# A change to a kernel

A Trainium2 kernel in raw Bass. Each change is traced through the code before it is run; then its result is given, and at the end why.

## The inputs

The reference program's inputs, by name, type and shape:

~~~text
x: float32 [64, 128, 256]
ctx_1024: float32 [64, 128, 256]
_lenS2: int32 [64]
mask_Bx1xSxS2_if1: int32 [64, 1, 128, 128]
L0_xattn_w_q: float32 [256, 256]
L0_xattn_b_q: float32 [256]
L0_xattn_w_k: float32 [256, 256]
L0_xattn_b_k: float32 [256]
L0_xattn_w_v: float32 [256, 256]
L0_xattn_b_v: float32 [256]
L0_xattn_w_o: float32 [256, 256]
L0_xattn_b_o: float32 [256]
L0_ffn_W1: float32 [1024, 256]
L0_ffn_b1: float32 [1024]
L0_ffn_W2: float32 [256, 1024]
L0_ffn_b2: float32 [256]
L1_xattn_W_q: float32 [256, 256]
L1_xattn_W_k: float32 [256, 256]
L1_xattn_W_v: float32 [256, 256]
L1_xattn_W_o: float32 [256, 256]
L1_ffn_W_base: float32 [256, 256]
L1_ffn_b_base: float32 [256]
L1_ffn_Wd1: float32 [8, 256, 64]
L1_ffn_bd1: float32 [8, 64]
L1_ffn_Wd2: float32 [8, 64, 256]
L1_ffn_bd2: float32 [8, 256]
L1_ffn_Wa_down: float32 [8, 256, 64]
L1_ffn_ba_down: float32 [8, 64]
L1_ffn_Wa_up: float32 [8, 64, 256]
L1_ffn_ba_up: float32 [8, 256]
~~~

## The kernel

This version passes the check below. Parts that the changes do not touch are left out, as marked.

~~~python
from contextlib import ExitStack
import numpy as np
import concourse.bass as bass
from concourse import mybir
F32 = mybir.dt.float32
F16 = mybir.dt.float16
BF16 = mybir.dt.bfloat16
I32 = mybir.dt.int32
U32 = mybir.dt.uint32
ALU = mybir.AluOpType
ACT = mybir.ActivationFunctionType
AX = mybir.AxisListType
RADD = bass.bass_isa.ReduceOp.add
P = 128
B = 64
D = 256
KD = D // P
H = 16
HD = D // H
F = 1024
KF = F // P
E = 8
R = 64
CB = 4
NC = 2
IB = CB * NC
ITERS = B // IB
CT = CB * P
AW = KD * R + D + 1
UNITS = 2 * IB
UH = H // 2
PAIRS = H // 2
LAG = 3
EPS = 1e-5
HUGE = 3e38
ROUND = 1.5 * 2.0 ** 23
SCALE = 0.25
FILL = (-4e9, -4e6)
def carry(eng, tally):
    eng.sem_inc(tally, 1)
def part_index(l, c, j, m):
    return ((2 * l + 1 - j) * NC + c) * KD + m
class Signal:
    def __init__(self, sem, per):
        self.sem, self.per = sem, per
    def prime(self, eng):
        eng.sem_inc(self.sem, self.per)
    def done(self, eng, it, n):
        eng.wait_ge(self.sem, it * self.per + (self.per + n + 1))
    def past(self, eng, it, n):
        eng.wait_ge(self.sem, it * self.per + (n + 1))
    def slot(self, eng, it, n, slots):
        if n >= slots:
            self.done(eng, it, n - slots)
        else:
            self.past(eng, it, self.per + n - slots)
def build(nc, x, ctx_in, lens, mask, wq0, bq0, wk0, bk0, wv0, bv0, wo0, bo0, w1t, b1, w2t, b2,
          wq1, wk1, wv1, wo1, w_base, wd1, bd1, wd2, bd2, adapters, out):
    with ExitStack() as ctx:
        def sb(name, shape, dt):
            return ctx.enter_context(nc.sbuf_tensor(name, shape, dt))
        def pb(name, shape):
            return ctx.enter_context(nc.psum_tensor(name, shape, F32))
        def sem(name):
            return ctx.enter_context(nc.semaphore(name))
        wq = [sb(f"wq{l}", [P, KD, D], F32) for l in range(2)]
        wk = [sb(f"wk{l}", [P, KD, D], F32) for l in range(2)]
# ... lines 68 to 90 left out
        ctxT = sb("ctxT", [P, NC, KD, CT], F32)
        bound = sb("bound", [P, 2, IB, P], BF16)
        xn = [sb(f"xn{c}", [P, CB, D], F32) for c in range(NC)]
        xT = [sb(f"xT{c}", [P, KD, CT], F32) for c in range(NC)]
        stats = sb("stats", [P, IB, 6], F32)
        mv = sb("mv", [P, IB, 2], F32)
        veps = sb("veps", [P, IB], F32)
        rstd = sb("rstd", [P, IB], F32)
        packed = sb("packed", [P, NC, 2, 2, KD, CT], F16)
        qst = sb("qst", [P, NC, PAIRS, CT], F16)
        kst = sb("kst", [P, NC, PAIRS, 2, CT], F16)
        v2 = sb("v2", [P, NC, CB, PAIRS, 4, HD], F32)
        sm = sb("sm", [P, 4, UH, P], F32)
        mx = sb("mx", [P, 4, UH], F32)
        pT = sb("pT", [P, 2, UH, P], F32)
        rden = sb("rden", [P, 2, 2 * P], F32)
        attT = sb("attT", [P, 2, 2 * P], F32)
        work = sb("work", [P, 2, 2, CT], F32)
        acc = sb("acc", [P, NC * CB * E], F32)
        lneg = sb("lneg", [1, NC * CB * E], F32)
        lmax = sb("lmax", [1, NC * CB, 8], F32)
        lidx = sb("lidx", [1, NC * CB, 8], U32)
        adapter = sb("adapter", [P, CB, AW], F32)
        dws = adapter[:, :, 0:KD * R].rearrange("p b (k r) -> p b k r", k=KD)
        ups = adapter[0:R + 2, :, KD * R:KD * R + D]
        aT = sb("aT", [R + 2, CT], F32)
        ctx_ld = sm[:, 0:2].rearrange("p s h t -> p (s h t)").rearrange("p (b d) -> p b d", d=D)
        x_ld = sm[:, 2:4].rearrange("p s h t -> p (s h t)").rearrange("p (b d) -> p b d", d=D)
        mask_ld = pT[:, 0].rearrange("p h t -> p (h t)").rearrange("p (b t) -> p b t", t=P).bitcast(I32)
        xs16 = [xT[c][:].rearrange("p k t -> p (k t)").bitcast(F16)
                .rearrange("p (s k t) -> p s k t", s=2, k=KD) for c in range(NC)]
        hh = [qst[:, 0], packed[:, 0].rearrange("p a b k t -> p (a b k) t")]
        hl = [qst[:, 1], packed[:, 1].rearrange("p a b k t -> p (a b k) t")]
        hd = [packed[:, c].rearrange("p a b k t -> p (a b k t)").bitcast(F32)
              .rearrange("p (m t) -> p m t", m=E // 2) for c in range(NC)]
        w1_ld = kst[:, 0].rearrange("p a b t -> p (a b t)").bitcast(F32)[:, 0:KD * F]
        w2_ld = kst[:, 1].rearrange("p a b t -> p (a b t)").bitcast(F32)[:, 0:KF * D]
        S = [pb(f"psS{k}", [P, 1024]) for k in range(2)]
        T = [pb(f"psT{k}", [P, 512]) for k in range(2)]
        V = pb("psV", [P, 512])
        O = pb("psO", [P, 512])
        def signal(name, per):
            return Signal(sem(name), per)
# ... lines 134 to 136 left out
        k_ready = signal("k_ready", 2 * NC)
        v_ready = signal("v_ready", 2 * NC)
        scores_ready = signal("scores_ready", 2 * UNITS)
        probsT_ready = signal("probsT_ready", 4 * UNITS)
        mixed_ready = signal("mixed_ready", 2 * IB)
        oproj_ready = signal("oproj_ready", 2 * IB)
        h_ready = signal("h_ready", KF)
        ffn_ready = signal("ffn_ready", NC)
# ... lines 145 to 148 left out
        up_ready = signal("up_ready", NC)
        ctxT_copied = signal("ctxT_copied", NC)
        xT_copied = signal("xT_copied", 4 * NC)
        qk_high = signal("qk_high", 2 * NC * 2 * KD)
        exp_done = signal("exp_done", 2 * UNITS)
        probsT_copied = signal("probsT_copied", 4 * UNITS)
        h_relu = signal("h_relu", NC * KF)
        hd_relu = signal("hd_relu", NC * E // 2)
        squared = signal("squared", NC * E * CB)
        a_relu = signal("a_relu", NC * CB)
        bound_part = signal("bound_part", 2)
        bound_ready = signal("bound_ready", 2)
        stats_done = signal("stats_done", 4 * IB)
        moments = signal("moments", 4 * IB)
        normed = signal("normed", 4 * IB)
        qk_low = signal("qk_low", 2 * NC * 2 * KD)
# ... lines 165 to 167 left out
        recip_done = signal("recip_done", 2 * IB)
        attT_ready = signal("attT_ready", 2 * IB)
# ... lines 170 to 177 left out
        expert_found = signal("expert_found", NC * CB)
        y_ready = signal("y_ready", NC)
        veps_ready = signal("veps_ready", 4 * NC)
        rstd_ready = signal("rstd_ready", 4 * NC)
        bias_added = signal("bias_added", 2 * NC)
        shifted = signal("shifted", 2 * UNITS)
        STACK = 16 * (4 * 4 + 8 * 4)
        GATHER = 16 * CB
        x_loaded, ctx_loaded, mask_loaded = sem("x_loaded"), sem("ctx_loaded"), sem("mask_loaded")
        stacked = [sem(f"stacked{c}") for c in range(NC)]
        gathered = sem("gathered")
        stored = [sem(f"stored{c}") for c in range(NC)]
        w_loaded, ffn_w_loaded = sem("w_loaded"), sem("ffn_w_loaded")
# ... lines 191 to 193 left out
        quant, staged_free = sem("quant"), sem("staged_free")
# ... lines 195 to 199 left out
        def rows(w):
            return w.rearrange("(k p) n -> p k n", p=P)
        def col(b):
            return b.rearrange("(k p) -> p k", p=P)
        def everywhere(b):
            return b.rearrange("(a n) -> a n", a=1).to_broadcast([P, D])
        WEIGHTS = [(ctx_w[:], rows(src)) for ctx_w, src in (
# ... lines 207 to 216 left out
        N_W = len(WEIGHTS)
        N_ZEROS = 3
        block = ctx.enter_context(nc.Block())
        @block.sync
        def _(sp):
            n_ffn = 0
            for dst, src in ((w1_ld.rearrange("p (k f) -> p k f", k=KD), w1t.rearrange("(k p) f -> p k f", p=P)),
                             (w2_ld.rearrange("p (k d) -> p k d", k=KF), w2t.rearrange("(k p) d -> p k d", p=P))):
                sp.dma_start(dst, src).then_inc(ffn_w_loaded, 16)
                n_ffn += 1
            sp.wait_ge(zeros_set, N_ZEROS)
            with nc.allow_non_contiguous_dma(reason="biases, one or a few for each partition, once"):
                for dst, src in WEIGHTS:
                    sp.dma_start(dst, src).then_inc(w_loaded, 16)
            def load(b0):
                sp.dma_start(ctx_ld, cv[:, bass.ds(b0, IB), :]).then_inc(ctx_loaded, 16)
                sp.dma_start(x_ld, xv[:, bass.ds(b0, IB), :]).then_inc(x_loaded, 16)
                sp.dma_start(mask_ld, mv_dram[:, bass.ds(b0, IB), :]).then_inc(mask_loaded, 16)
            load(0)
            with sp.Fori(0, ITERS) as it:
                for l in range(2):
                    for j in (1, 0):
                        for c in range(NC):
                            if l == 0:
                                scores_ready.past(sp, it, UNITS + 8 * c + 7)
                            else:
                                scores_ready.done(sp, it, 8 * c + 7)
                                ffn_ready.done(sp, it, 0)
                            qk_high.done(sp, it, part_index(l, c, j, KD - 1))
                            qk_low.done(sp, it, part_index(l, c, j, KD - 1))
                            for part in range(2):
                                if j == 0:
                                    for r in range(4):
                                        src = packed[32 * r:32 * r + 32, c, j, part]
                                        for quad in (2 * part, 2 * part + 1):
                                            sp.dma_start(qst[32 * quad:32 * quad + 32, c, r:PAIRS:4, :], src)\
                                                .then_inc(stacked[c], 16)
                                else:
                                    for r in range(8):
                                        src = packed[16 * r:16 * r + 16, c, j, part]
                                        for quad in (part, part + 2):
                                            row = 32 * quad + 16 * (r % 2)
                                            sp.dma_start(kst[row:row + 16, c, r // 2:PAIRS:4, r % 2, :], src)\
                                                .then_inc(stacked[c], 16)
                mixed_ready.done(sp, it, 2 * IB - 1)
                load((it + 1) % ITERS * IB)
                for c in range(NC):
                    if c:
                        up_ready.done(sp, it, c - 1)
                    else:
                        up_ready.past(sp, it, NC - 1)
                    for b in range(CB):
                        expert_found.done(sp, it, c * CB + b)
                        carry(sp, sp_tally)
                        e = sp.value_load(lidx[0:1, c * CB + b, 0:1], min_val=0, max_val=E - 1)
                        sp.dma_start(adapter[:, b, :], adapters[bass.ds(e, 1)].rearrange("a p n -> p (a n)"))\
                            .then_inc(gathered, 16)
            for loaded in (ctx_loaded, x_loaded, mask_loaded):
                sp.wait_ge(loaded, 16 * (ITERS + 1))
            sp.wait_ge(stored[0], 16 * (ITERS + 1))
            sp.wait_ge(stored[1], 16 * (ITERS + 1))
        @block.gpsimd
        def _(pool):
            for s in (veps_ready, rstd_ready, bias_added, shifted):
                s.prime(pool)
            nc.gpsimd.memset(ident[:], 0.0).then_inc(consts_set, 1)
            nc.gpsimd.memset(sel[:], 0.0).then_inc(consts_set, 1)
            nc.gpsimd.memset(ones[:], 1.0).then_inc(consts_ready, 1)
            nc.gpsimd.memset(mhalf[:], -0.5).then_inc(consts_ready, 1)
            nc.gpsimd.iota(kpos[:], pattern=[[1, P]], base=0, channel_multiplier=0,
                           allow_small_or_imprecise_dtypes=True).then_inc(consts_ready, 1)
            pool.wait_ge(consts_set, 2)
            nc.gpsimd.affine_select(out=ident[:], in_=ident[:], compare_op=ALU.not_equal, fill=1.0,
                                    base=0, pattern=[[-1, P]], channel_multiplier=1).then_inc(consts_ready, 1)
            nc.gpsimd.memset(sel[:, 0, 0:HD], 1.0).then_inc(consts_ready, 1)
            nc.gpsimd.memset(sel[:, 1, HD:2 * HD], 1.0).then_inc(consts_ready, 1)
            for w in range(2):
                pool.wait_ge(gamma_part, w + 1)
                nc.gpsimd.partition_all_reduce(gam[:, 2 + w:3 + w], gam[:, w:w + 1], P, RADD).then_inc(gamma_sum, 1)
            pool.wait_ge(w_loaded, 16 * N_W)
            pool.wait_ge(consts_ready, 7)
            def rstd_of(it, s, c):
                moments.done(pool, it, (s * NC + c) * CB + CB - 1)
                if s:
                    normed.done(pool, it, ((s - 1) * NC + c) * CB + CB - 1)
                else:
                    normed.past(pool, it, (3 * NC + c) * CB + CB - 1)
                b0 = c * CB
                carry(pool, pool_tally)
                nc.gpsimd.tensor_scalar(veps[:, b0:b0 + CB], mv[:, b0:b0 + CB, 1], EPS, None, ALU.add)\
                    .then_inc(veps_ready.sem, 1)
                veps_ready.done(pool, it, s * NC + c)
                nc.gpsimd.tensor_tensor(rstd[:, b0:b0 + CB], veps[:, b0:b0 + CB], mhalf[:, 0:CB], ALU.pow)\
                    .then_inc(rstd_ready.sem, 1)
            with pool.Fori(0, ITERS) as it:
                pool.wait_ge(x_loaded, it * 16 + 16)
                for c in range(NC):
                    pool.wait_ge(stored[c], it * 16 + 16)
                    nc.gpsimd.tensor_tensor(xr[:, c * CB:c * CB + CB, :], x_ld[:, c * CB:c * CB + CB, :],
                                            bob[:].unsqueeze(1).to_broadcast([P, CB, D]), ALU.add)\
                        .then_inc(bias_added.sem, 1)
                    rstd_of(it, 0, c)
                for l in range(2):
                    for u in range(UNITS):
                        g = UNITS * l + u
                        max_done.done(pool, it, g)
                        nc.gpsimd.tensor_tensor(sm[:, g % 4], sm[:, g % 4],
                                                mx[:, g % 4].unsqueeze(2).to_broadcast([P, UH, P]),
                                                ALU.subtract).then_inc(shifted.sem, 1)
                    for c in range(NC):
                        rstd_of(it, 2 * l + 1, c)
                    if l == 0:
                        for c in range(NC):
                            normed.done(pool, it, (NC + c) * CB + CB - 1)
                            blk = xr[:, c * CB:c * CB + CB, :]
                            nc.gpsimd.tensor_tensor(blk, blk, b2b[:].unsqueeze(1).to_broadcast([P, CB, D]),
                                                    ALU.add).then_inc(bias_added.sem, 1)
                        for c in range(NC):
                            rstd_of(it, 2, c)
        @block.scalar
        def _(act):
            for s in (ctxT_copied, xT_copied, qk_high, exp_done, probsT_copied, h_relu, hd_relu,
                      squared, a_relu):
                s.prime(act)
            for c in range(NC):
                act.sem_inc(stored[c], 16)
                act.sem_inc(stacked[c], 16)
            act.wait_ge(w_loaded, 16 * N_W)
            def store(it, c):
                y_ready.done(act, it, c)
                act.dma_start(outv[:, bass.ds(it * IB + c * CB, CB), :],
                              xr[:, c * CB:c * CB + CB, :]).then_inc(stored[c], 16)
            def copy_xT(it, s, c):
                xT_ready.done(act, it, s * NC + c)
                if s == 0:
                    up_ready.past(act, it, c)
                elif s == 1:
                    q_ready.done(act, it, c)
                elif s == 2:
                    h_ready.done(act, it, 4 * c + 3)
                else:
                    q_ready.done(act, it, NC + c)
                if s == 1:
                    nc.scalar.activation(xs16[c][:, 0].rearrange("p k t -> p (k t)"), S[0][:], ACT.Copy)\
                        .then_inc(xT_copied.sem, 1)
                else:
                    nc.scalar.activation(xT[c][:].rearrange("p k t -> p (k t)"), S[0][:], ACT.Copy)\
                        .then_inc(xT_copied.sem, 1)
            def high_parts(it, l, c, j):
                (k_ready if j else q_ready).done(act, it, 2 * l + c)
                if j:
                    act.wait_ge(stacked[c], (it * 2 + l) * STACK + 16)
                    if l:
                        ffn_ready.done(act, it, 1)
                    else:
                        recon_ready.past(act, it, NC * E - 1)
                src = S[0] if j else S[1]
                for m in range(KD):
                    nc.scalar.activation(packed[:, c, j, 0, m], src[:, m * CT:m * CT + CT], ACT.Identity,
                                         bias=bqk[:, l, j, m:m + 1]).then_inc(qk_high.sem, 1)
            def attention(it, l):
                for t in range(UNITS + LAG):
                    if 2 <= t < UNITS + 2:
                        g = UNITS * l + t - 2
                        shifted.done(act, it, g)
                        nc.scalar.activation(sm[:, g % 4], sm[:, g % 4], ACT.Exp, scale=SCALE)\
                            .then_inc(exp_done.sem, 1)
                    if t >= LAG:
                        u = t - LAG
                        g = UNITS * l + u
                        if g >= 2:
                            mixed_ready.done(act, it, g // 2 - 1)
                        else:
                            mixed_ready.past(act, it, 2 * IB - 1)
                            bound_ready.done(act, it, 0)
                        for q in range(2):
                            probsT_ready.done(act, it, 2 * g + q)
                            nc.scalar.activation(pT[:, u % 2, 4 * q:4 * q + 4].rearrange("p h t -> p (h t)"),
                                                 T[q][:], ACT.Copy).then_inc(probsT_copied.sem, 1)
            with act.Fori(0, ITERS) as it:
                for c in range(NC):
                    ctxT_ready.done(act, it, c)
                    v_ready.past(act, it, 2 * NC - 1)
                    nc.scalar.activation(ctxT[:, c].rearrange("p k t -> p (k t)"), S[c][:], ACT.Copy)\
                        .then_inc(ctxT_copied.sem, 1)
                for l in range(2):
                    for c in range(NC):
                        high_parts(it, l, c, 1)
                    for c in range(NC):
                        copy_xT(it, 2 * l, c)
                        high_parts(it, l, c, 0)
                    attention(it, l)
                    if l == 0:
                        for c in range(NC):
                            copy_xT(it, 1, c)
                            for m in range(KF):
# ... lines 413 to 418 left out
                                nc.scalar.activation(work[:, m // 2 % 2, m % 2],
                                                     S[(m // 2 + 1) % 2][:, (m % 2) * CT:(m % 2) * CT + CT],
                                                     ACT.Relu, bias=b1s[:, m:m + 1]).then_inc(h_relu.sem, 1)
                for c in range(NC):
                    copy_xT(it, 3, c)
                    act.wait_ge(stacked[c], (it * 2 + 2) * STACK + 16)
                    for m in range(E // 2):
                        if m % 2 == 0:
                            hd_ready.done(act, it, 2 * c + m // 2)
                        nc.scalar.activation(hd[c][:, m], S[(m // 2 + 1) % 2][:, (m % 2) * CT:(m % 2) * CT + CT],
                                             ACT.Relu, bias=bd1s[:, m:m + 1]).then_inc(hd_relu.sem, 1)
                    if c == 0:
                        loss_ready.past(act, it, NC - 1)
# ... lines 432 to 450 left out
        def _(dve):
# ... lines 452 to 455 left out
            for z in (wd2s, bqk, bvb):
                nc.vector.memset(z[:], 0.0).then_inc(zeros_set, 1)
            nc.vector.memset(v2[:], 0.0).then_inc(quant, 1)
            nc.vector.memset(aT[R:R + 2, :], 1.0).then_inc(consts_ready, 1)
            dve.wait_ge(ffn_w_loaded, 32)
# ... lines 461 to 464 left out
            for w, (ld, dst) in enumerate(((w1_ld, w1q), (w2_ld, w2q))):
                dve.wait_ge(gamma_sum, w + 1)
                nc.vector.tensor_scalar(gam[:, 4 + w:5 + w], gam[:, 2 + w:3 + w], 1.0 / (F * D), EPS, ALU.mult,
                                        ALU.add).then_inc(quant, 1)
                n += 1
                dve.wait_ge(quant, n)
                nc.vector.reciprocal(gam[:, 6 + w:7 + w], gam[:, 4 + w:5 + w]).then_inc(quant, 1)
                n += 1
                dve.wait_ge(quant, n)
                nc.vector.tensor_scalar(ld, ld, gam[:, 6 + w:7 + w], ROUND, ALU.mult, ALU.add).then_inc(quant, 1)
                n += 1
                dve.wait_ge(quant, n)
                nc.vector.tensor_scalar(ld, ld, ROUND, 1.0, ALU.subtract, ALU.min).then_inc(quant, 1)
                n += 1
                dve.wait_ge(quant, n)
                nc.vector.tensor_scalar(dst[:].rearrange("p k n -> p (k n)"), ld, -1.0, None, ALU.max)\
                    .then_inc(quant, 1)
                n += 1
            dve.wait_ge(quant, n)
            nc.vector.memset(kst[:].rearrange("p c a b t -> p (c a b t)").bitcast(F32), 0.0).then_inc(quant, 1)
            dve.wait_ge(w_loaded, 16 * N_W)
            nc.vector.tensor_copy(lens_f[:], lens_i[:]).then_inc(quant, 1)
            dve.wait_ge(quant, n + 2)
            dve.wait_ge(consts_ready, 7)
            def statistics(it, s, b):
                n = s * IB + b
                c = b // CB
                if s == 0:
                    src = x_ld
                    dve.wait_ge(x_loaded, it * 16 + 16)
                else:
                    src = xr
                    if s == 2:
                        ffn_added.done(dve, it, c)
                    else:
                        att_added.done(dve, it, IB * (s // 2) + b)
                moments.slot(dve, it, n, IB)
                nc.vector.bn_stats(stats[:, b], src[:, b, :]).then_inc(stats_done.sem, 1)
            def aggregate(it, s, b):
                n = s * IB + b
                stats_done.done(dve, it, n)
                normed.slot(dve, it, n, IB)
                carry(dve, dve_tally)
                nc.vector.bn_aggr(mv[:, b], stats[:, b]).then_inc(moments.sem, 1)
            def normalise(it, s, c):
                rstd_ready.done(dve, it, s * NC + c)
                xT_ready.slot(dve, it, s * NC + c, NC)
                for b in range(CB):
                    src = (x_ld if s == 0 else xr)[:, c * CB + b, :]
                    k = c * CB + b
                    nc.vector.tensor_scalar(xn[c][:, b], src, mv[:, k, 0:1], rstd[:, k:k + 1], ALU.subtract,
                                            ALU.mult).then_inc(normed.sem, 1)
            def low_parts(it, l, c, j):
                src = S[0] if j else S[1]
                for m in range(KD):
                    qk_high.done(dve, it, part_index(l, c, j, m))
                    nc.vector.scalar_tensor_tensor(out=packed[:, c, j, 1, m], in0=src[:, m * CT:m * CT + CT],
                                                   scalar=bqk[:, l, j, m:m + 1], in1=packed[:, c, j, 0, m],
                                                   op0=ALU.add, op1=ALU.subtract).then_inc(qk_low.sem, 1)
            def values(it, l, c):
                v_ready.done(dve, it, 2 * l + c)
                mixed_ready.slot(dve, it, l * IB + c * CB + CB - 1, IB)
                for b in range(CB):
                    nc.vector.tensor_tensor(v2[:, c, b, :, 0:4:3, :],
                                            S[1][:, b * D:b * D + D].rearrange("p (a s d) -> p a s d", a=PAIRS, s=2),
                                            bvb[:, l].rearrange("p (a s d) -> p a s d", a=PAIRS, s=2),
                                            ALU.add).then_inc(v_copied.sem, 1)
            def attention(it, l):
                for t in range(UNITS + 9):
                    b1_, b2_, b3_ = t - 6, t - 8, t - 9
                    if t < UNITS:
                        g = UNITS * l + t
                        scores_ready.done(dve, it, g)
                        if g >= 4:
                            probsT_ready.done(dve, it, 2 * (g - 4) + 1)
                        elif g < 2:
                            ctxT_ready.done(dve, it, NC - 1)
                        else:
                            bias_added.done(dve, it, NC - 1)
                            normed.done(dve, it, IB - 1)
                        nc.vector.tensor_tensor(sm[:, g % 4], S[t % 2][:].rearrange("p (h t) -> p h t", t=P),
                                                bound[:, l, t // 2].unsqueeze(1).to_broadcast([P, UH, P]),
                                                ALU.min).then_inc(masked.sem, 1)
                        masked.done(dve, it, g)
                        shifted.slot(dve, it, g, 4)
                        nc.vector.reduce_max(mx[:, g % 4], sm[:, g % 4], AX.X).then_inc(max_done.sem, 1)
                    if b1_ >= 0 and b1_ % 2 == 0 and b1_ // 2 < IB:
                        g = l * IB + b1_ // 2
                        mixed_ready.done(dve, it, g)
                        attT_ready.slot(dve, it, g, 2)
                        nc.vector.reciprocal(rden[:, g % 2], V[:, 2 * P:4 * P]).then_inc(recip_done.sem, 1)
                    if b1_ >= 0 and b1_ % 2 == 0 and b1_ // 2 < IB:
                        g = l * IB + b1_ // 2
                        recip_done.done(dve, it, g)
                        oproj_ready.slot(dve, it, g, 2)
                        nc.vector.tensor_tensor(attT[:, g % 2], V[:, 0:2 * P], rden[:, g % 2], ALU.mult)\
                            .then_inc(attT_ready.sem, 1)
                    if b2_ >= 0 and b2_ % 2 == 0 and b2_ // 2 < IB:
                        b = b2_ // 2
                        g = l * IB + b
                        oproj_ready.done(dve, it, g)
                        if l == 0:
                            bias_added.done(dve, it, b // CB)
                        nc.vector.tensor_tensor(xr[:, b], O[:, 0:D], xr[:, b], ALU.add).then_inc(att_added.sem, 1)
                    if b3_ >= 0 and b3_ % 2 == 0 and b3_ // 2 < IB:
                        statistics(it, 2 * l + 1, b3_ // 2)
                    if t - 10 >= 0 and t % 2 == 0 and (t - 10) // 2 < IB:
                        aggregate(it, 2 * l + 1, (t - 10) // 2)
                    if t == 19:
                        normalise(it, 2 * l + 1, 0)
                normalise(it, 2 * l + 1, 1)
            with dve.Fori(0, ITERS) as it:
                for b in range(IB):
                    statistics(it, 0, b)
# ... lines 579 to 591 left out
                    .then_inc(bound_ready.sem, 1)
                bound_part.done(dve, it, 1)
                nc.vector.tensor_scalar(bound[:, 1], bound[:, 1], FILL[1], None, ALU.add)\
                    .then_inc(bound_ready.sem, 1)
                for l in range(2):
                    for c in range(NC):
                        low_parts(it, l, c, 1)
                        values(it, l, c)
                        if c == 0:
                            for n in range(NC):
                                normalise(it, 2 * l, n)
                    for c in range(NC):
                        low_parts(it, l, c, 0)
                    attention(it, l)
                    if l == 0:
                        for c in range(NC):
                            xT_copied.done(dve, it, NC + c)
                            nc.vector.tensor_tensor(xs16[c][:, 1].rearrange("p k t -> p (k t)"), S[0][:],
                                                    xs16[c][:, 0].rearrange("p k t -> p (k t)"),
                                                    ALU.subtract).then_inc(x_low.sem, 1)
                            if c == 0:
                                scores_ready.done(dve, it, UNITS - 1)
                            else:
                                for k in range(NC):
                                    dve.wait_ge(stacked[k], (it * 2 + 1) * STACK + 16)
                            for j in range(KF // 2):
                                h_relu.done(dve, it, KF * c + 2 * j + 1)
                                nc.vector.tensor_copy(hh[c][:, 2 * j:2 * j + 2], work[:, j % 2])\
                                    .then_inc(h_high.sem, 1)
                                h_high.done(dve, it, 4 * c + j)
                                nc.vector.tensor_tensor(hl[c][:, 2 * j:2 * j + 2], work[:, j % 2],
# ... lines 623 to 671 left out
        def _(pe):
# ... lines 673 to 677 left out
            pe.wait_ge(consts_ready, 7)
            pe.wait_ge(quant, 13)
            reader = {"S0": (y_ready, 0), "S1": (y_ready, 1), "T0": (a_relu, CB - 1), "T1": (a_relu, 2 * CB - 1),
                      "V": (loss_out, 1), "O": (att_added, 2 * IB - 1)}
            first = dict(reader)
            seen = set()
            def claim(it, tile, signal_, n):
                sig, m = reader[tile]
                if tile in seen:
                    sig.done(pe, it, m)
                else:
                    sig.past(pe, it, m)
                seen.add(tile)
                reader[tile] = (signal_, n)
            def flip(it, dst, src, last):
                for k in range(KD):
                    for b in range(CB):
                        ins = nc.tensor.transpose(dst[:, k * CT + b * P:k * CT + b * P + P],
                                                  src[:, b, k * P:k * P + P], ident[:])
                ins.then_inc(last.sem, 1)
            def transpose_x(it, s, c):
                claim(it, "S0", *((x_low, c) if s == 1 else (xT_copied, s * NC + c)))
                normed.done(pe, it, s * IB + c * CB + CB - 1)
                flip(it, S[0], xn[c], xT_ready)
            def project(dst, w, src, last):
                for m in range(KD):
                    for k in range(KD):
                        ins = nc.tensor.matmul(dst[:, m * CT:m * CT + CT], w[:, k, m * P:m * P + P], src[:, k],
                                               start=(k == 0), stop=(k == KD - 1))
                ins.then_inc(last.sem, 1)
            def attention(it, l):
                def scores(u):
                    g = UNITS * l + u
                    b, c = u // 2, u // 8
                    claim(it, f"S{u % 2}", masked, g)
                    if u % 8 == 0:
                        pe.wait_ge(stacked[c], (it * 2 + l + 1) * STACK + 16)
                    t0 = (b % CB) * P
                    for a in range(4):
                        pair = 4 * (u % 2) + a
                        ins = nc.tensor.matmul(
                            S[u % 2][:, a * 2 * P:a * 2 * P + 2 * P], qst[:, c, pair, t0:t0 + P],
                            kst[:, c, pair, :, t0:t0 + P], start=True, stop=True)
                    ins.then_inc(scores_ready.sem, 1)
                def transposes(u):
                    g = UNITS * l + u
                    exp_done.done(pe, it, g)
                    for q in range(2):
                        claim(it, f"T{q}", probsT_copied, 2 * g + q)
                        for h in range(4):
                            ins = nc.tensor.transpose(T[q][:, h * P:h * P + P], sm[:, g % 4, 4 * q + h], ident[:])
                        ins.then_inc(probsT_ready.sem, 1)
                def mix(u):
                    g = UNITS * l + u
                    b, half = u // 2, u % 2
                    c = b // CB
                    if half == 0:
                        claim(it, "V", attT_ready, l * IB + b)
                        v_copied.done(pe, it, l * IB + b)
                    probsT_copied.done(pe, it, 2 * g + 1)
                    for part in range(2):
                        for s in range(2):
                            for a in range(4):
                                pair = 4 * half + a
                                w = v2[:, c, b % CB, pair, 2 * s:2 * s + 2] if part == 0 else sel[:, s]
                                if part == 0:
                                    w = w.rearrange("p s d -> p (s d)")
                                ins = nc.tensor.matmul(
                                    V[32 * a:32 * a + 32, (2 * part + half) * P:(2 * part + half) * P + P], w,
                                    pT[:, half, 2 * a + s], start=(s == 0), stop=(s == 1))
                    if half:
                        ins.then_inc(mixed_ready.sem, 1)
                def output(b):
                    g = l * IB + b
                    claim(it, "O", att_added, g)
                    attT_ready.done(pe, it, g)
                    for k in range(KD):
                        ins = nc.tensor.matmul(O[:, 0:D], attT[:, g % 2, k * P:k * P + P], wo[l][:, k],
                                               start=(k == 0), stop=(k == KD - 1))
                    ins.then_inc(oproj_ready.sem, 1)
                for t in range(UNITS + LAG + 4):
                    if t < UNITS:
                        scores(t)
                    if LAG <= t < UNITS + LAG:
                        transposes(t - LAG)
                    if LAG + 1 <= t < UNITS + LAG + 1:
                        mix(t - LAG - 1)
                    if t >= 7 and t % 2 == 1 and (t - 7) // 2 < IB:
                        output((t - 7) // 2)
            with pe.Fori(0, ITERS) as it:
                pe.wait_ge(ctx_loaded, it * 16 + 16)
                for c in range(NC):
                    claim(it, f"S{c}", ctxT_copied, c)
                    flip(it, S[c], ctx_ld[:, c * CB:c * CB + CB], ctxT_ready)
                for l in range(2):
                    for c in range(NC):
                        if l == 0:
                            ctxT_copied.done(pe, it, c)
                        claim(it, "S0", qk_low, part_index(l, c, 1, KD - 1))
                        project(S[0], wk[l], ctxT[:, c], k_ready)
                        claim(it, "S1", v_copied, l * IB + c * CB + CB - 1)
                        for b in range(CB):
                            for k in range(KD):
                                ins = nc.tensor.matmul(S[1][:, b * D:b * D + D], ctxT[:, c, k, b * P:b * P + P],
                                                       wv[l][:, k], start=(k == 0), stop=(k == KD - 1))
                        ins.then_inc(v_ready.sem, 1)
# ... lines 784 to 854 left out
_ARGS = [
# ... lines 856 to 863 left out
_TRANSPOSED = {"w1t", "w2t", "wq1", "wk1", "wv1", "wo1"}
def lay_out_adapters(wa_down, wa_up, ba_up, b_base, ba_down):
    a = np.zeros((E, P, AW), np.float32)
    for k in range(KD):
        a[:, :, k * R:k * R + R] = wa_down[:, k * P:k * P + P, :]
    a[:, 0:R, KD * R:KD * R + D] = wa_up
    a[:, R, KD * R:KD * R + D] = ba_up
    a[:, R + 1, KD * R:KD * R + D] = b_base
    a[:, 0:R, AW - 1] = ba_down
    return a
def kernel(**inputs):
# ... lines 875 to 878 left out
    for name, key in _ARGS:
# ... lines 880 to 882 left out
        args.append(nc.dram_tensor(f"in_{name}", a.shape, mybir.dt.from_np(a.dtype), kind="ExternalInput").ap())
# ... lines 884 to 886 left out
    args.append(nc.dram_tensor("in_adapters", a.shape, F32, kind="ExternalInput").ap())
    y = nc.dram_tensor("out_y", (B, P, D), F32, kind="ExternalOutput").ap()
# ... lines 889 to 893 left out
~~~

## The check

Each version is built for the chip and then run in the instruction-level simulator with its race detector on. The run must end, and the outputs must be finite and agree with the reference within bounds. A version can fail by a data race, a semaphore race, a deadlock, NaN or inf, wrong values, a read of memory that it has not written, or a refusal by the build. The simulator fills memory that was never written with NaN and refuses most reads of bytes that still belong to an earlier tile. The race detector takes semaphore waits and drains, with what follows from them, as order. Queue order serves between TensorE's matmuls and transposes, except in the row-tile case below; on another engine it does not order a compute instruction's write after an earlier compute instruction's read, whatever the distance. It also counts as data races, when nothing orders them, two engines on one PSUM bank and 32-partition quadrant, reads included; two matmuls from different row tiles of one tiling mode into one bank and quadrant; and two Pool instructions in which different Q7 cores both read or both write the same 16 partitions, the cores being counted from each operand's start partition. A wait on an engine's compute instruction covers its earlier compute instructions. Most reads of SBUF or PSUM bytes last written under another tensor's name are refused, padding included.

## Change 1, to the kernel above

~~~diff
--- before.py
+++ after.py
@@ -97,14 +97,14 @@
         veps = sb("veps", [P, IB], F32)
         rstd = sb("rstd", [P, IB], F32)
         packed = sb("packed", [P, NC, 2, 2, KD, CT], F16)
-        qst = sb("qst", [P, NC, PAIRS, CT], F16)
-        kst = sb("kst", [P, NC, PAIRS, 2, CT], F16)
+        qst = sb("qst", [P, NC, 4, KD, CT], F16)
+        kst = sb("kst", [P, NC, 4, 2, KD, CT], F16)
         v2 = sb("v2", [P, NC, CB, PAIRS, 4, HD], F32)
         sm = sb("sm", [P, 4, UH, P], F32)
         mx = sb("mx", [P, 4, UH], F32)
         pT = sb("pT", [P, 2, UH, P], F32)
-        rden = sb("rden", [P, 2, 2 * P], F32)
-        attT = sb("attT", [P, 2, 2 * P], F32)
+        mixed = sb("mixed", [P, 2, 4 * P], F32)
+        attT = mixed[:, :, 0:2 * P]
         work = sb("work", [P, 2, 2, CT], F32)
         acc = sb("acc", [P, NC * CB * E], F32)
         lneg = sb("lneg", [1, NC * CB * E], F32)
@@ -119,12 +119,12 @@
         mask_ld = pT[:, 0].rearrange("p h t -> p (h t)").rearrange("p (b t) -> p b t", t=P).bitcast(I32)
         xs16 = [xT[c][:].rearrange("p k t -> p (k t)").bitcast(F16)
                 .rearrange("p (s k t) -> p s k t", s=2, k=KD) for c in range(NC)]
-        hh = [qst[:, 0], packed[:, 0].rearrange("p a b k t -> p (a b k) t")]
-        hl = [qst[:, 1], packed[:, 1].rearrange("p a b k t -> p (a b k) t")]
+        hh = [qst[:, 0].rearrange("p r k t -> p (r k) t"), packed[:, 0].rearrange("p a b k t -> p (a b k) t")]
+        hl = [qst[:, 1].rearrange("p r k t -> p (r k) t"), packed[:, 1].rearrange("p a b k t -> p (a b k) t")]
         hd = [packed[:, c].rearrange("p a b k t -> p (a b k t)").bitcast(F32)
               .rearrange("p (m t) -> p m t", m=E // 2) for c in range(NC)]
-        w1_ld = kst[:, 0].rearrange("p a b t -> p (a b t)").bitcast(F32)[:, 0:KD * F]
-        w2_ld = kst[:, 1].rearrange("p a b t -> p (a b t)").bitcast(F32)[:, 0:KF * D]
+        w1_ld = kst[:, 0].rearrange("p r s k t -> p (r s k t)").bitcast(F32)[:, 0:KD * F]
+        w2_ld = kst[:, 1].rearrange("p r s k t -> p (r s k t)").bitcast(F32)[:, 0:KF * D]
         S = [pb(f"psS{k}", [P, 1024]) for k in range(2)]
         T = [pb(f"psT{k}", [P, 512]) for k in range(2)]
         V = pb("psV", [P, 512])
@@ -152,6 +152,7 @@
         qk_high = signal("qk_high", 2 * NC * 2 * KD)
         exp_done = signal("exp_done", 2 * UNITS)
         probsT_copied = signal("probsT_copied", 4 * UNITS)
+        mixed_copied = signal("mixed_copied", 2 * IB)
         h_relu = signal("h_relu", NC * KF)
         hd_relu = signal("hd_relu", NC * E // 2)
         squared = signal("squared", NC * E * CB)
@@ -181,7 +182,7 @@
         rstd_ready = signal("rstd_ready", 4 * NC)
         bias_added = signal("bias_added", 2 * NC)
         shifted = signal("shifted", 2 * UNITS)
-        STACK = 16 * (4 * 4 + 8 * 4)
+        STACK = 16 * (4 + 2 * 4)
         GATHER = 16 * CB
         x_loaded, ctx_loaded, mask_loaded = sem("x_loaded"), sem("ctx_loaded"), sem("mask_loaded")
         stacked = [sem(f"stacked{c}") for c in range(NC)]
@@ -244,20 +245,20 @@
                                 ffn_ready.done(sp, it, 0)
                             qk_high.done(sp, it, part_index(l, c, j, KD - 1))
                             qk_low.done(sp, it, part_index(l, c, j, KD - 1))
-                            for part in range(2):
+                            for quad in range(4):
+                                part = quad // 2 if j == 0 else quad % 2
+                                src = packed[:, c, j, part].rearrange("p k t -> p (k t)")
                                 if j == 0:
-                                    for r in range(4):
-                                        src = packed[32 * r:32 * r + 32, c, j, part]
-                                        for quad in (2 * part, 2 * part + 1):
-                                            sp.dma_start(qst[32 * quad:32 * quad + 32, c, r:PAIRS:4, :], src)\
-                                                .then_inc(stacked[c], 16)
+                                    sp.dma_start(
+                                        qst[32 * quad:32 * quad + 32, c].rearrange("p r k t -> r p (k t)"),
+                                        src.rearrange("(r p) n -> r p n", p=32)).then_inc(stacked[c], 16)
                                 else:
-                                    for r in range(8):
-                                        src = packed[16 * r:16 * r + 16, c, j, part]
-                                        for quad in (part, part + 2):
-                                            row = 32 * quad + 16 * (r % 2)
-                                            sp.dma_start(kst[row:row + 16, c, r // 2:PAIRS:4, r % 2, :], src)\
-                                                .then_inc(stacked[c], 16)
+                                    for s in range(2):
+                                        row = 32 * quad + HD * s
+                                        sp.dma_start(
+                                            kst[row:row + HD, c, :, s].rearrange("p r k t -> r p (k t)"),
+                                            src.rearrange("(r s p) n -> s r p n", s=2, p=HD)[s])\
+                                            .then_inc(stacked[c], 16)
                 mixed_ready.done(sp, it, 2 * IB - 1)
                 load((it + 1) % ITERS * IB)
                 for c in range(NC):
@@ -335,7 +336,7 @@
                             rstd_of(it, 2, c)
         @block.scalar
         def _(act):
-            for s in (ctxT_copied, xT_copied, qk_high, exp_done, probsT_copied, h_relu, hd_relu,
+            for s in (ctxT_copied, xT_copied, qk_high, exp_done, probsT_copied, mixed_copied, h_relu, hd_relu,
                       squared, a_relu):
                 s.prime(act)
             for c in range(NC):
@@ -375,13 +376,18 @@
                     nc.scalar.activation(packed[:, c, j, 0, m], src[:, m * CT:m * CT + CT], ACT.Identity,
                                          bias=bqk[:, l, j, m:m + 1]).then_inc(qk_high.sem, 1)
             def attention(it, l):
-                for t in range(UNITS + LAG):
+                for t in range(UNITS + 2 + LAG):
+                    if t >= 6 and t % 2 == 0 and (t - 6) // 2 < IB:
+                        g = l * IB + (t - 6) // 2
+                        mixed_ready.done(act, it, g)
+                        oproj_ready.slot(act, it, g, 2)
+                        nc.scalar.activation(mixed[:, g % 2], V[:], ACT.Copy).then_inc(mixed_copied.sem, 1)
                     if 2 <= t < UNITS + 2:
                         g = UNITS * l + t - 2
                         shifted.done(act, it, g)
                         nc.scalar.activation(sm[:, g % 4], sm[:, g % 4], ACT.Exp, scale=SCALE)\
                             .then_inc(exp_done.sem, 1)
-                    if t >= LAG:
+                    if LAG <= t < UNITS + LAG:
                         u = t - LAG
                         g = UNITS * l + u
                         if g >= 2:
@@ -481,7 +487,7 @@
                     .then_inc(quant, 1)
                 n += 1
             dve.wait_ge(quant, n)
-            nc.vector.memset(kst[:].rearrange("p c a b t -> p (c a b t)").bitcast(F32), 0.0).then_inc(quant, 1)
+            nc.vector.memset(kst[:].rearrange("p c r s k t -> p (c r s k t)").bitcast(F32), 0.0).then_inc(quant, 1)
             dve.wait_ge(w_loaded, 16 * N_W)
             nc.vector.tensor_copy(lens_f[:], lens_i[:]).then_inc(quant, 1)
             dve.wait_ge(quant, n + 2)
@@ -530,8 +536,8 @@
                                             bvb[:, l].rearrange("p (a s d) -> p a s d", a=PAIRS, s=2),
                                             ALU.add).then_inc(v_copied.sem, 1)
             def attention(it, l):
-                for t in range(UNITS + 9):
-                    b1_, b2_, b3_ = t - 6, t - 8, t - 9
+                for t in range(UNITS + 10):
+                    b1_, b2_, b3_ = t - 6, t - 9, t - 10
                     if t < UNITS:
                         g = UNITS * l + t
                         scores_ready.done(dve, it, g)
@@ -550,14 +556,11 @@
                         nc.vector.reduce_max(mx[:, g % 4], sm[:, g % 4], AX.X).then_inc(max_done.sem, 1)
                     if b1_ >= 0 and b1_ % 2 == 0 and b1_ // 2 < IB:
                         g = l * IB + b1_ // 2
-                        mixed_ready.done(dve, it, g)
-                        attT_ready.slot(dve, it, g, 2)
-                        nc.vector.reciprocal(rden[:, g % 2], V[:, 2 * P:4 * P]).then_inc(recip_done.sem, 1)
-                    if b1_ >= 0 and b1_ % 2 == 0 and b1_ // 2 < IB:
-                        g = l * IB + b1_ // 2
+                        mixed_copied.done(dve, it, g)
+                        den = mixed[:, g % 2, 2 * P:4 * P]
+                        nc.vector.reciprocal(den, den).then_inc(recip_done.sem, 1)
                         recip_done.done(dve, it, g)
-                        oproj_ready.slot(dve, it, g, 2)
-                        nc.vector.tensor_tensor(attT[:, g % 2], V[:, 0:2 * P], rden[:, g % 2], ALU.mult)\
+                        nc.vector.tensor_tensor(attT[:, g % 2], attT[:, g % 2], den, ALU.mult)\
                             .then_inc(attT_ready.sem, 1)
                     if b2_ >= 0 and b2_ % 2 == 0 and b2_ // 2 < IB:
                         b = b2_ // 2
@@ -568,8 +571,8 @@
                         nc.vector.tensor_tensor(xr[:, b], O[:, 0:D], xr[:, b], ALU.add).then_inc(att_added.sem, 1)
                     if b3_ >= 0 and b3_ % 2 == 0 and b3_ // 2 < IB:
                         statistics(it, 2 * l + 1, b3_ // 2)
-                    if t - 10 >= 0 and t % 2 == 0 and (t - 10) // 2 < IB:
-                        aggregate(it, 2 * l + 1, (t - 10) // 2)
+                    if t - 11 >= 0 and t % 2 == 1 and (t - 11) // 2 < IB:
+                        aggregate(it, 2 * l + 1, (t - 11) // 2)
                     if t == 19:
                         normalise(it, 2 * l + 1, 0)
                 normalise(it, 2 * l + 1, 1)
@@ -714,10 +717,9 @@
                         pe.wait_ge(stacked[c], (it * 2 + l + 1) * STACK + 16)
                     t0 = (b % CB) * P
                     for a in range(4):
-                        pair = 4 * (u % 2) + a
                         ins = nc.tensor.matmul(
-                            S[u % 2][:, a * 2 * P:a * 2 * P + 2 * P], qst[:, c, pair, t0:t0 + P],
-                            kst[:, c, pair, :, t0:t0 + P], start=True, stop=True)
+                            S[u % 2][:, a * 2 * P:a * 2 * P + 2 * P], qst[:, c, a, u % 2, t0:t0 + P],
+                            kst[:, c, a, :, u % 2, t0:t0 + P], start=True, stop=True)
                     ins.then_inc(scores_ready.sem, 1)
                 def transposes(u):
                     g = UNITS * l + u
@@ -732,7 +734,7 @@
                     b, half = u // 2, u % 2
                     c = b // CB
                     if half == 0:
-                        claim(it, "V", attT_ready, l * IB + b)
+                        claim(it, "V", mixed_copied, l * IB + b)
                         v_copied.done(pe, it, l * IB + b)
                     probsT_copied.done(pe, it, 2 * g + 1)
                     for part in range(2):
@@ -755,15 +757,15 @@
                         ins = nc.tensor.matmul(O[:, 0:D], attT[:, g % 2, k * P:k * P + P], wo[l][:, k],
                                                start=(k == 0), stop=(k == KD - 1))
                     ins.then_inc(oproj_ready.sem, 1)
-                for t in range(UNITS + LAG + 4):
+                for t in range(UNITS + LAG + 5):
                     if t < UNITS:
                         scores(t)
                     if LAG <= t < UNITS + LAG:
                         transposes(t - LAG)
                     if LAG + 1 <= t < UNITS + LAG + 1:
                         mix(t - LAG - 1)
-                    if t >= 7 and t % 2 == 1 and (t - 7) // 2 < IB:
-                        output((t - 7) // 2)
+                    if t >= 8 and t % 2 == 0 and (t - 8) // 2 < IB:
+                        output((t - 8) // 2)
             with pe.Fori(0, ITERS) as it:
                 pe.wait_ge(ctx_loaded, it * 16 + 16)
                 for c in range(NC):
~~~

### Trace

1. The diff, hunk by hunk.
 - `qst` becomes `[P, NC, 4, KD, CT]` and `kst` becomes `[P, NC, 4, 2, KD, CT]`. `rden` and the old `attT` give way to `mixed` `[P, 2, 512]` F32, with `attT` a view of its first 256 columns.
 - `hh`, `hl`, `w1_ld` and `w2_ld` are re-viewed.
 - A new semaphore `mixed_copied` has per = 16, and ScalarE primes it.
 - `STACK` changes from 768 to 192, and the stacking DMAs become 4 for q and 8 for k, with permuted views.
 - ScalarE's attention gains a copy of bank `V` into `mixed`, over 21 trips.
 - The kst memset view is renamed.
 - VectorE's attention does the reciprocal and multiply in SBUF, with later stages shifted by one trip, over 26 trips.
 - TensorE gets new q/k indices, a new reader for `V`, and `output` one trip later, over 24 trips.

2. Space. `mixed` takes 2*512*4 = 4096 bytes per partition. The old `rden` and `attT` took 2048 each. `qst` and `kst` keep their sizes, because PAIRS = 8 = 4*KD. There is no growth.

3. Are the stacked values the same? The old q copy put rows 32r of part k into pairs r and r+4, so pair 4k+r held (r, k). The new layout stores [r, k], and scores read `qst[:, c, a, u % 2, ...]`, which is pair 4*(u%2)+a. For k, `"(r s p) n -> s r p n"` with p = 16 sends row 32r+16s+p to `kst[row+p, c, r, s]`, with row = 32*quad+16s. The old code used `r // 2` and `r % 2` of its eight groups, which is the same pair.
 - Parts for q: quads 0,1 take part 0 and quads 2,3 take part 1, the same as `(2 * part, 2 * part + 1)`. For k: part = quad % 2, the same as `(part, part + 2)`.
 - The zero halves of `kst` lie at rows 32*quad+16(1-s) of slot s. No stacking DMA touches them, and the memset covers the whole tensor.

4. Semaphore count. Each l and c gets 4 + 4*2 = 12 DMAs of 16, which is 192 = `STACK`. Scores at it = 0, l = 0 wait for 192+16, where the 16 is ScalarE's prime. At l = 1 they wait for 400, and at the last trip (it = 7, l = 1) for 16*192+16. All are full totals, so no partial count satisfies them.

5. DMA shapes. The q source view is [4, 32, 1024] and its destination `"p r k t -> r p (k t)"` is also [4, 32, 1024]. The k views are both [4, 16, 1024]. `(k t)` merges, since k steps 512 = CT in both buffers. Elements match one to one, and every named element lies inside its tensor.
 - The leading dim is r, with partitions in dim 1. The Trainium skill's DMA page warns that an SBUF-side pattern whose non-leading dim steps whole partitions builds and runs, but the DGE applies later steps inside one partition's row. Both sides have that form: the source steps 32 partitions and then 1, and the destination steps 1024 elements and then one partition.
 - Read that way, a source step of one 16384-byte row, taken 31 times, would leave the tensor. Read as the flat pattern of the view, the bytes are exactly those of step 3. The printed lines do not say which reading the simulator takes, so this stays open.

6. Who writes the bytes the DMAs read? `qk_high` and `qk_low` for m = KD-1 cover both parts of `packed[:, c, j]`. Overwriting qst/kst waits on `scores_ready` for unit 8c+7, and `packed` is rewritten only after `stacked` reaches its total. These waits are unchanged.

7. ScalarE's new copy. At t = 6+2b it waits for `mixed_ready` b, then for `oproj_ready.slot(g, 2)`. For g = 0, it = 0 the slot asks 16+0-2+1 = 15. The prime of `oproj_ready` is not among the printed lines, but VectorE made the identical call before. For g = 2 it waits for output(0). That output follows `attT_ready` 0, so VectorE's reads of slot 0 are finished as well as TensorE's.

8. VectorE reads `mixed` after `mixed_copied.done`. `reciprocal(den, den)` is exactly in place, `recip_done` then orders the multiply, and the multiply's `attT_ready` orders TensorE. All operands are SBUF F32 starting at partition 0, so none is illegal. The removed `mixed_ready` wait is implied by `mixed_copied`, and the removed `attT_ready.slot` and `oproj_ready.slot` by ScalarE's slot wait.

9. Bank `V`. `mix` of even u claims it with `mixed_copied`. At b = 0, l = 0 the prior reader is `loss_out`, and from b = 1 it is the copy of b-1. Only ScalarE reads `V` in attention now, and its `mixed_ready` wait and TensorE's claim with `mixed_copied` keep these two engines apart on that bank. The loss's claim lines are left out, but `reader["V"]` is updated by the call itself.

10. Could the queues deadlock? For b, mix(2b+1) runs at PE t = 2b+5 and needs the probs copies of ScalarE t = 2b+4. ScalarE's copy follows at t = 2b+6.
 - PE mix(2b+2) at t = 2b+6 needs that copy. ScalarE's t = 2b+5 work needs transposes(2b+2), issued at PE t = 2b+5. That closes.
 - VectorE t = 2b+6 needs scores(2b+6), which PE issues before mix(2b+2), then the copy. Output(b) at PE t = 2b+8 needs VectorE t = 2b+6, and scores(2b+8) needs `masked` 2b+6 from that same trip.
 - VectorE's add at t = 2b+9 needs output(b) of PE t = 2b+8. No cycle appears.

11. Last trips. For b = 7: copy at t = 20 of 21 trips, output at 22 of 24, add at 23, statistics at 24, aggregate at 25 of 26. `aggregate` for b = 3 falls at t = 17, before `normalise` at t = 19. Pool needs only `max_done` through unit 15 first, and VectorE issues that at t = 15. Statistics follow the add of their batch through `att_added`.

12. Weighing. Counts, waits, bank ownership and values close. The riskiest access is the stacking DMA with partitions in the second dim. The element mapping of step 3 and the in-range views of step 5 close it for a flat reading, while the skill's warning speaks of the chip. That access holds nearly all the remaining doubt: misaddressing or a refusal would be met there first. The forecast is a narrow pass.

Verdict before the run: it passes the check (chance of passing: 56 in 100).

### Result

The version was refused by the build.

~~~text
AssertionError: Cannot rearrange SBTensorHandle or PSumTensorHandle across different partitions
  line 892, in kernel: build(nc, *args, y)
  line 221, in build: @block.sync
  line 259, in _: kst[row:row + HD, c, :, s].rearrange("p r k t -> r p (k t)"),
~~~

## Trying a fix

The build refuses a rearrange across partitions at line 259, on `kst[row:row + HD, c, :, s].rearrange("p r k t -> r p (k t)")`, which moves the partition dim behind `r`. The loop takes `j` = 1 first, so k stacking meets it before q. Step 5 saw this form and step 12 allowed for a refusal, but neither settled it. The q destination has the same permutation, and `"(r s p) n -> s r p n"` and `"(r p) n -> r p n"` split the partitions of `packed`. The repair must keep partitions as dim 0, so each `r` needs its own DMA: 4*4 for q, 4*2*4 for k. `STACK` must then be 16*48 = 768, or waits pass early. The new layouts and ScalarE's copy of `V` stay.

~~~diff
--- before.py
+++ after.py
@@ -183,5 +183,5 @@
         bias_added = signal("bias_added", 2 * NC)
         shifted = signal("shifted", 2 * UNITS)
-        STACK = 16 * (4 + 2 * 4)
+        STACK = 16 * (4 * 4 + 4 * 2 * 4)
         GATHER = 16 * CB
         x_loaded, ctx_loaded, mask_loaded = sem("x_loaded"), sem("ctx_loaded"), sem("mask_loaded")
@@ -248,16 +248,16 @@
                             for quad in range(4):
                                 part = quad // 2 if j == 0 else quad % 2
-                                src = packed[:, c, j, part].rearrange("p k t -> p (k t)")
-                                if j == 0:
-                                    sp.dma_start(
-                                        qst[32 * quad:32 * quad + 32, c].rearrange("p r k t -> r p (k t)"),
-                                        src.rearrange("(r p) n -> r p n", p=32)).then_inc(stacked[c], 16)
-                                else:
-                                    for s in range(2):
-                                        row = 32 * quad + HD * s
-                                        sp.dma_start(
-                                            kst[row:row + HD, c, :, s].rearrange("p r k t -> r p (k t)"),
-                                            src.rearrange("(r s p) n -> s r p n", s=2, p=HD)[s])\
+                                for r in range(4):
+                                    if j == 0:
+                                        sp.dma_start(qst[32 * quad:32 * quad + 32, c, r],
+                                                     packed[32 * r:32 * r + 32, c, j, part])\
                                             .then_inc(stacked[c], 16)
+                                    else:
+                                        for s in range(2):
+                                            row = 32 * quad + HD * s
+                                            first_row = 32 * r + HD * s
+                                            sp.dma_start(kst[row:row + HD, c, r, s],
+                                                         packed[first_row:first_row + HD, c, j, part])\
+                                                .then_inc(stacked[c], 16)
                 mixed_ready.done(sp, it, 2 * IB - 1)
                 load((it + 1) % ITERS * IB)
~~~

Each stacking DMA now slices partitions in dim 0 on both sides, with shapes [32, 2, 512] for q and [16, 2, 512] for k, and no rearrange remains there. The 16 + 32 DMAs give 768, equal to `STACK`, and row 32r+16s+p lands where the scores read it. No space changes. The refusal hid everything after it, so ScalarE's copy of `V` and the shifted trips run for the first time, but their waits close in the trace. Left-out lines carry the rest of the risk. Chance of passing: 84 in 100.

The patched version passed the check.

The pass confirms that stacking views with partitions first build, that 48 DMAs agree with `STACK` = 768, and that the check accepts the rest of the change, ScalarE's copy of `V` included; the patched version was not run on a chip. The patch cures the fault and gives up the merged DMAs, going back to 16 for q and 32 for k. Both branches were mended in one run, so a refusal of the q form alone, or of the views that split the partitions of `packed`, is likely, not proven.

## Why change 1 failed

The rule comes from the builder's message: a rearrange of an `SBTensorHandle` or `PSumTensorHandle` may not reach across partitions, so in such a rearrange the partition axis has to stay whole and first. Before the change, integer row slices such as `packed[32 * r:32 * r + 32, c, j, part]` chose the partitions, and the step in `r:PAIRS:4` ran along the free dimension. No partition axis was moved or split.

On a chip. The build refuses this version, so no program exists and nothing reaches a chip.

The trace in hindsight. Step 5 reached the right line and let it go. It saw "partitions in dim 1" and left open which reading the simulator takes. It assumed the view would be built at all and asked only how it would be run. Step 12 did name "a refusal" at that access, yet leaned on the "element mapping" and the "in-range views", which say nothing about legality. Step 5 also gave one destination step for both branches: 1024 elements is right for `qst`, but `r` steps 2 * KD * CT = 2048 elements in `kst`.

The code pointed the other way: the version before the change copied row group by row group, and its printed on-chip rearranges keep `p` first. The rule of the Trainium skill's DMA page, that a DMA takes the partition from dim 0 only, made these operands wrong for the chip. That page says such a pattern builds; the refusal is the builder's own check.

The count in step 4 (12 DMAs, 192) agreed with its `STACK`, but the build stopped at the first of those DMAs. Steps 7 to 11 concern code that was first run in the patched version, and its pass agrees with their conclusions.

To carry over. When a change rearranges on-chip views, for instance to merge several SBUF DMAs into one, check that the partition axis stays whole and first in each view. A correct element mapping does not make a view with partitions in a later dim legal.
